# A change to a kernel

A Trainium2 kernel in raw Bass for eight cores. Each change is traced through the code before it is run; then its result is given, and at the end why.

## The inputs

From the reference program:

~~~python
kernel_name = 'mk_conv_seq_d4_conv_nhwc256_r4_e3513c'
~~~

The reference program's inputs, by name, type and shape, before any split over the cores:

~~~text
x: float32 [8, 56, 56, 64]
L0_conv_w_theta: float32 [64, 32]
L0_conv_b_theta: float32 [32]
L0_conv_w_phi: float32 [64, 32]
L0_conv_b_phi: float32 [32]
L0_conv_w_g: float32 [64, 32]
L0_conv_b_g: float32 [32]
L0_conv_w_out: float32 [32, 64]
L0_conv_b_out: float32 [64]
L1_conv_Wq: float32 [64, 64]
L1_conv_Wk: float32 [64, 64]
L1_conv_Wv1: float32 [64, 64]
L1_conv_Wv2: float32 [64, 64]
L1_conv_Wo: float32 [64, 64]
L1_conv_W1: float32 [64, 128]
L1_conv_b1: float32 [128]
L1_conv_W2: float32 [128, 64]
L1_conv_b2: float32 [64]
L1_conv_g_agg: float32 [64]
L1_conv_be_agg: float32 [64]
L1_conv_g_out: float32 [64]
L1_conv_be_out: float32 [64]
L2_conv_wqkv1: float32 [384, 64]
L2_conv_a1: float32 [1, 16]
L2_conv_g1: float32 [64]
L2_conv_b1: float32 [64]
L2_conv_wqkv2: float32 [384, 64]
L2_conv_a2: float32 [1, 16]
L2_conv_g2: float32 [64]
L2_conv_b2: float32 [64]
L2_conv_wqkv3: float32 [384, 64]
L2_conv_a3: float32 [1, 16]
L2_conv_g3: float32 [64]
L2_conv_b3: float32 [64]
L2_conv_wqkv4: float32 [384, 64]
L2_conv_a4: float32 [1, 16]
L2_conv_g4: float32 [64]
L2_conv_b4: float32 [64]
L2_conv_proj_w: float32 [64, 320]
L2_conv_proj_b: float32 [64]
L2_conv_gp: float32 [64]
L2_conv_bp: float32 [64]
L2_conv_edge_skel: int32 [2, 49]
L2_conv_edge_cay: int32 [2, 120]
L3_conv_w1: float32 [2, 8, 8, 8]
L3_conv_b1: float32 [2, 8, 8]
L3_conv_w2: float32 [2, 8, 8, 8]
L3_conv_b2: float32 [2, 8, 8]
~~~

## The kernel

This version passes the check below. Parts that the changes do not touch are left out, as marked.

~~~python
from contextlib import ExitStack
import numpy as np
import concourse.bass as bass
from concourse import mybir
F32 = mybir.dt.float32
BF16 = mybir.dt.bfloat16
ALU = mybir.AluOpType
ACT = mybir.ActivationFunctionType
AX = mybir.AxisListType
CORES = 8
B, H, W, C = 1, 56, 56, 64
N = H * W
P = 128
def on_chip(nc, ctx, signals, stage):
    def buffer(name, shape, dt=F32):
        return ctx.enter_context(nc.sbuf_tensor(f"{stage}_{name}", shape, dt))
    def semaphore(name):
        return signals.enter_context(nc.semaphore(f"{stage}_{name}"))
    return buffer, semaphore, ctx.enter_context(nc.psum_tensor(f"{stage}_banks", [P, 8, 512], F32))
def shifted(ap, offset, dims):
    return bass.AP(ap.tensor, ap.offset + offset, [list(ap.ap[0])] + [list(d) for d in dims])
def wait_for(engine, signal, value):
    if value > 0:
        engine.wait_ge(signal, value)
X_FIRST = 8
X_PARTS = (2, 4)
def load_rows(queue, dst, x, first, rest):
    ROW, NT = 64, H // 2
# ... lines 29 to 35 left out
def nonlocal_stage(nc, signals, x, w_theta, b_theta, w_phi, b_phi, w_g, b_g, w_out, b_out, identity, ident, tokens, later):
    D = w_theta.shape[1]
    A = D + 1
    TT = 2 * W
    NT = N // TT
    ROW = 64
    NQ = 8 * W
    QC = N // NQ
    PER = NQ // TT
    KT = [P] * (N // P) + [N % P]
    NK = len(KT)
    PAIRS = (NK + 1) // 2
    UNITS = QC * PAIRS
    G = 15
# ... lines 50 to 73 left out
    OWNER = {"T": "act", "P": "act", "G": "act", "A": "dve", "R": "act", "Y": "dve"}
# ... lines 75 to 82 left out
    with ExitStack() as ctx:
        sb, sem, ps = on_chip(nc, ctx, signals, "nl")
# ... lines 85 to 100 left out
        ident_in, w_in, wg_in, wo_in = sem("ident_in"), sem("w_in"), sem("wg_in"), sem("wo_in")
        cleared, ones_made, made, ident_b_made, warm_ready = sem("cleared"), sem("ones_made"), sem("made"), sem("ident_b_made"), sem("warm_ready")
        x_first, x_rest = sem("x_first"), sem("x_rest")
        side_mm, act_out, dve_out = sem("side_mm"), sem("act_out"), sem("dve_out")
        nmax_step, nmax_ready = sem("nmax_step"), sem("nmax_ready")
        score_mm, probs_ready, pv_done = sem("score_mm"), sem("probs_ready"), sem("pv_done")
        y_ready, rec_ready, out_ready = sem("y_ready"), sem("rec_ready"), sem("out_ready")
        out_of = {"act": act_out, "dve": dve_out}
        block = ctx.enter_context(nc.Block())
# ... lines 110 to 113 left out
        def _(sp):
            load_rows(sp, x_in, x, x_first, x_rest)
            load_later(sp)
        @block.tensor
        def _(pe):
            on_bank = {}
            def free(bank):
                if bank in on_bank:
                    e, count = emptied(on_bank[bank])
                    pe.wait_ge(out_of[e], count)
# ... lines 124 to 212 left out
            at = len(early)
# ... lines 214 to 227 left out
        def _(act):
            act.dma_start(ident[:, :], identity).then_inc(ident_in, 16)
            for t, w, v in ((w4[THETA], w_theta, b_theta), (w4[PHI], w_phi, b_phi)):
                act.dma_start(t[0:C, :, :], w.unsqueeze(1).broadcast_to([C, 4, D])).then_inc(w_in, 16)
                act.dma_start(t[C:C + 1, :, :], v.unsqueeze(0).unsqueeze(0).broadcast_to([1, 4, D])).then_inc(w_in, 16)
            act.wait_ge(cleared, 2)
            act.dma_start(wg[0:C, 0:D], w_g).then_inc(wg_in, 16)
            act.dma_start(wg[C:C + 1, 0:D], b_g.unsqueeze(0)).then_inc(wg_in, 16)
            for r in (0, 64):
                act.dma_start(wo[r:r + D, 0:C], w_out).then_inc(wo_in, 16)
                act.dma_start(wo[r + D:r + A, 0:C], b_out.unsqueeze(0)).then_inc(wo_in, 16)
            act.preload_act_table_set("natural_log_exp_and_others")
            def side_job(n):
# ... lines 241 to 252 left out
                if what == "G" and m == 0:
                    act.activation(g[:, 0:G, :], bank[:, 0:G * A].rearrange("p (m a) -> p m a", a=A), ACT.Copy).then_inc(act_out, 1)
                if what == "G" and m == 1:
                    act.activation(g[:, G:NK - 1, :], bank[:, 0:(NK - 1 - G) * A].rearrange("p (m a) -> p m a", a=A), ACT.Copy)
                    act.activation(g[0:KT[-1], NK - 1, :], bank[0:KT[-1], (NK - 1 - G) * A:(NK - G) * A], ACT.Copy).then_inc(act_out, 1)
            for n in range(len(early)):
                side_job(n)
            at = len(early)
            for n in range(UNITS + 1):
                if n < UNITS:
                    c, u = n // PAIRS, n % PAIRS
                    for m in pair(u):
# ... lines 265 to 268 left out
                        act.activation(probs[0:KT[m], i % 4, :], ps[0:KT[m], S_BANKS[i % 3], 0:NQ], ACT.Exp).then_inc(probs_ready, 1)
                if n:
                    for _ in beside[n - 1]:
                        side_job(at)
                        at += 1
            for _ in beside[UNITS]:
                side_job(at)
                at += 1
        @block.vector
        def _(dve):
# ... lines 279 to 285 left out
            dve.memset(wg[C:C + 1, D:A], 1.0).then_inc(made, 1)
            dve.memset(wo[D:A, C:C + 1], 1.0).then_inc(made, 1)
            dve.memset(wo[64 + D:64 + A, C:C + 1], 1.0).then_inc(made, 1)
            dve.wait_ge(ident_in, 16)
            dve.tensor_copy(ident_b[:, :], ident[:, :]).then_inc(ident_b_made, 1)
            def side_job(n):
                what, m = JOBS[n]
                if what == "A":
# ... lines 294 to 301 left out
            def maxima(c):
# ... lines 303 to 305 left out
                for n in range(PIECES):
                    dve.wait_ge(nmax_step, c * STEPS + 2 * n + 1)
                    ins = dve.tensor_copy(nmax_cols[:, :, :, n], rest.unsqueeze(2).broadcast_to([TT, PER, 2]))
                    if n == PIECES - 1:
                        ins.then_inc(nmax_ready, 1)
                        break
                    ins.then_inc(nmax_step, 1)
                    dve.wait_ge(nmax_step, c * STEPS + 2 * n + 2)
                    dve.tensor_tensor(left[:, n, :], rest, nmax_cols[:, :, 0, n], ALU.subtract).then_inc(nmax_step, 1)
                    rest = left[:, n, :]
            def sums_out(c):
                dve.wait_ge(pv_done, (c + 1) * PAIRS)
                for r in (0, 64):
                    ins = dve.tensor_copy(y[r:r + A, c % 2, :, 0:W], ps[r:r + A, 6 + c % 2, 0:NQ].rearrange("p (r w) -> p r w", w=W))
                ins.then_inc(y_ready, 1)
            def tokens_out(c, n):
# ... lines 322 to 326 left out
                dve.tensor_tensor(o[:, ts, :], pt[:, :, 0:C], rec[:, ts].unsqueeze(2).broadcast_to([P, PER, C]), ALU.mult).then_inc(dve_out, 1)
# ... lines 328 to 331 left out
            at = len(early)
            for n in range(UNITS + 1):
# ... lines 334 to 337 left out
                for _ in beside[n]:
                    side_job(at)
                    at += 1
        @block.gpsimd
        def _(pool):
            pool.memset(xT[C:C + 1, :], 1.0).then_inc(ones_made, 1)
            pool.wait_ge(ones_made, 1)
            clear_later(pool)
def triangle_stage(nc, signals, tokens, turned_or_nodes, k):
    HEADS, DK = 8, 8
    HH = HEADS // 2
    ROW = 64
    TT = 2 * ROW
    NT = H // 2
    CH = 8 * W
    NC = N // CH
    JP = 64
    PAD = JP * W
    GR = 4
    IIS = H // GR
    UI = 8
    NU = H // UI
    WB = 3
    SC = IIS * W
# ... lines 362 to 369 stand in the diff
    TL = 4
    NTL = W // TL
    TURNS = [[], [0], [1], [2, 3], [4, 5]] + [[tl] for tl in range(6, NTL)] + [[]]
    SUM_BANK, V2_BANK = 5, 7
    V_BANKS, S_BANKS = (0, 1, 6, 7), (2, 3, 4, 5)
    FIRST_T_BANKS = (0, 1, 4, 5)
    GROUPS = H // 4
    EPS = 1e-5
    T2 = NT // 2
    HALVES = [slice(0, T2), slice(T2, NT)]
    GT = T2 // 2
    FT = [(t, min(t + 4, h.stop)) for h in HALVES for t in range(h.start, h.stop, 4)]
    FT_HALF = len(FT) // 2
    K_BY = ["dve" if c % 2 == 0 else "act" for c in range(NC)]
    ident, smask, wk, wq, wv, wo, w1, w2, b1c, rows, ones = (k[n] for n in ("ident", "smask", "wk", "wq", "wv", "wo", "w1", "w2", "b1c", "rows", "ones"))
    with ExitStack() as ctx:
        sb, sem, ps = on_chip(nc, ctx, signals, "tri")
        x_t = tokens
        third = turned_or_nodes
        xT = third[:, :]
        S = sb("S", [P, HH, JP, W])
# ... lines 391 to 397 stand in the diff
        qT = v1s_[:, DK + V1S:DK + V1S + PAD]
        v1p, v2s = sb("v1p", [P, H, HH * DK]), sb("v2s", [P, HH, DK, W])
        stat = sb("stat", [P, 4, NT])
        km = area[:, 0:HH * N].rearrange("p (h n) -> p h n", h=HH)
        wv_ = area[:, 2 * TURNED:2 * TURNED + WB * WV].rearrange("p (b i d l) -> p b i d l", b=WB, i=UI, d=DH)
# ... lines 403 to 416 stand in the diff
        pads_cleared, v1s_cleared, woz_made = sem("pads_cleared"), sem("v1s_cleared"), sem("woz_made")
        prep_mm, prep_act, prep_dve, x_twice = sem("prep_mm"), sem("prep_act"), sem("prep_dve"), sem("x_twice")
        max_mm, max_out, max_step, less_ready = sem("max_mm"), sem("max_out"), sem("max_step"), sem("less_ready")
        s_mm, exp_done = sem("s_mm"), sem("exp_done")
        t_mm, t_act, t_dve, v1s_done = sem("t_mm"), sem("t_act"), sem("t_dve"), sem("v1s_done")
        dve_unit, pool_unit, used, v2_ready = sem("dve_unit"), sem("pool_unit"), sem("used"), sem("v2_ready")
        sum_mm, log_done, guessed, newton, rsum_done, half_done = (sem(n) for n in ("sum_mm", "log_done", "guessed", "newton", "rsum_done", "half_done"))
        wo_mm, wo_out, y_mm, ln = sem("wo_mm"), sem("wo_out"), sem("y_mm"), sem("ln")
# ... lines 425 to 430 stand in the diff
        for c in range(NC):
            PREP += [("K", c), ("Q", c)] + [("V", c // 2 - 1)] * (c % 2 == 0 and c > 0)
        FIRST_V = len(PREP)
        PREP += [("V", c) for c in range(3, NC)]
        BESIDE = {("max", 4): 3, ("max", 9): 4, ("exp", 4): 5, ("exp", 9): 6}
        PREP_BANK = [(V_BANKS + S_BANKS)[n % 8] if n < FIRST_V else V_BANKS[(n - FIRST_V) % 4] for n in range(len(PREP))]
        PREP_BY = {"T": lambda c: "act", "K": lambda c: K_BY[c], "Q": lambda c: "act" if K_BY[c] == "dve" else "dve", "V": lambda c: "act"}
        PREP_AT = {job: n for n, job in enumerate(PREP)}
# ... lines 439 to 442 left out
        ALL_V = sum(PREP_BY[w](c) == "act" for w, c in PREP)
        def turned_by(p, tl):
            return "dve" if p == 0 and tl % 2 else "act"
        t_by = {"act": t_act, "dve": t_dve}
        def taken_turns(p, tl, e):
            return sum(turned_by(q, t) == e for q in range(p + 1) for t in range(NTL if q < p else tl + 1))
        def t_bank(p, tl):
            return FIRST_T_BANKS[tl % 4] if p == 0 else tl % 2
# ... lines 451 to 459 stand in the diff
        def buffer_before(p, u):
            e, count = made_units(p, u)
            depth = WB if e == "dve" else POOL_WB
            return [q * UNITS + v + 1 for q in range(HH) for v in range(UNITS) if made_units(q, v) == (e, count - depth)]
        def s_bank(t, b):
# ... lines 465 to 470 stand in the diff
                e, count = prepared(n)
                pe.wait_ge(prep_by[e], count)
            on_bank = {}
            def prepare(n):
                what, c = PREP[n]
                if PREP_BANK[n] in on_bank:
                    emptied(on_bank[PREP_BANK[n]])
                on_bank[PREP_BANK[n]] = n
# ... lines 479 to 489 left out
                if what == "V":
                    pe.wait_ge(x_twice, NC)
                    for m in range(8):
                        n_ = 8 * c + m
                        for v in range(2):
                            x_j = shifted(xT[C * v:C * v + C, :], n_ * W, [[1, JP]]) if v == 0 else shifted(xT[C * v:C * v + C, :], n_, [[W, JP]])
                            mm = pe.matmul(pt[64 * v:64 * v + JP, m * C:(m + 1) * C], x_j, wv[C * v:C * v + C, 0:C], start=True, stop=True)
                mm.then_inc(prep_mm, 1)
            def score_tiles(t):
                for step in range(2):
                    for b in range(2):
                        for s in range(2):
                            j, r = 4 * t + 2 * b + step, 32 * (2 * b + s)
                            mm = pe.matmul(ps[64 * s:64 * s + JP, s_bank(t, b), step * HW:(step + 1) * HW].rearrange("p (h l) -> p h l", l=W),
                                           shifted(qT[r:r + 32, :], j, [[W, JP]]), km[r:r + 32, :, j * W:(j + 1) * W], start=True, stop=True)
# ... lines 505 to 510 left out
            for t in range(GROUPS):
# ... lines 512 to 516 left out
            for t in range(GROUPS):
                if t < 2:
                    pe.wait_ge(max_out, GROUPS - 1 + t)
# ... lines 520 to 523 left out
                    prepare(PREP_AT["V", BESIDE["exp", t]])
            def transposes(p, tls):
                if p == 0:
                    pe.wait_ge(exp_done, GROUPS)
                ring = len(FIRST_T_BANKS) if p == 0 else 2
                for tl in tls:
                    if tl >= ring:
                        e = turned_by(p, tl - ring)
                        pe.wait_ge(t_by[e], taken_turns(p, tl - ring, e))
# ... lines 533 to 552 stand in the diff
                for u in range(UNITS):
                    dh, ub = u // NU, u % NU
                    if ub == 0:
# ... lines 556 to 562 stand in the diff
                    products = buffer_of(p, u)
                    for r in range(2):
                        ii = 2 * ub + r
                        for d in range(DH):
                            for g in range(GR):
                                at = DK + dh * V1S + ((GR * ii + g) * DH + d) * PITCH - (DH * dh + d)
                                mm = pe.matmul(ps[32 * g:32 * g + 2 * DK, out_bank(p, ii // 7), (ii % 7) * W:(ii % 7 + 1) * W],
                                               v1s_[:, at:at + 2 * DK], products[:, GR * r + g, d, :], start=(dh == 0 and ii % 7 == 0 and d == 0), stop=(dh == 1 and ii % 7 == 6 and d == DH - 1))
                    mm.then_inc(used, 1)
            pe.wait_ge(half_done, 2 * HH)
            pe.wait_ge(woz_made, 1 + GR)
            for n in range(4):
                hf, gp = n // 2, n % 2
                if n >= 2:
                    pe.wait_ge(wo_out, n - 1)
                for p in range(HH):
                    for m in range(2):
                        mm = pe.matmul(ps[64 * m:64 * m + C, n % 2, 0:HC], woz[:, 2 * gp + m, p, :], A[p][:, hf * HC:(hf + 1) * HC], start=(p == 0), stop=(p == HH - 1))
# ... lines 581 to 614 left out
        def scaled_copy(engine, e, dst, src, scale):
            return engine.activation(dst, src, ACT.Copy, scale=scale) if e == "act" else engine.tensor_scalar(dst, src, scale, None, ALU.mult)
        def plain_copy(engine, e, dst, src):
            return engine.activation(dst, src, ACT.Copy) if e == "act" else engine.tensor_copy(dst, src)
        def keys_queries(engine, e, values_out=None):
            for n, (what, c) in enumerate(PREP[:FIRST_V]):
                pt, cols = ps[:, PREP_BANK[n], :], slice(c * CH, (c + 1) * CH)
                if what == "T" and e == "act":
                    engine.wait_ge(prep_mm, n + 1)
                    engine.activation(xT[0:C, cols].rearrange("p (r w) -> p r w", w=W), pt[0:C, :].rearrange("p (r w) -> p r w", w=ROW)[:, :, 0:W], ACT.Copy).then_inc(prep_act, 1)
                if what == "T" and e == "dve":
                    engine.wait_ge(prep_act, prepared(n)[1])
                    engine.tensor_copy(xT[C:2 * C, cols], xT[0:C, cols]).then_inc(x_twice, 1)
                if what == "V" and e == "act":
                    values_out(n)
                if what in "KQ" and PREP_BY[what](c) == e:
                    engine.wait_ge(prep_mm, n + 1)
                    if what == "K":
                        for m in range(HH):
                            ins = scaled_copy(engine, e, km[:, slot(m), cols], pt[:, 0:CH], smask[:, m:m + 1])
                    else:
                        ins = plain_copy(engine, e, qT[:, cols], pt[:, 0:CH])
                    ins.then_inc(prep_by[e], 1)
# ... lines 638 to 644 stand in the diff
            def values_out(n):
                c, pt = PREP[n][1], ps[:, PREP_BANK[n], :]
                act.wait_ge(prep_mm, n + 1)
                for s in range(2):
                    rows, cs = slice(64 * s, 64 * s + 64), slice(HH * DK * s, HH * DK * (s + 1))
                    act.activation(v1p[rows, 8 * c:8 * c + 8, :], pt[0:64, :].rearrange("p (i c) -> p i c", c=C)[:, :, cs], ACT.Copy)
                    ins = act.activation(v2s[rows, :, :, 8 * c:8 * c + 8].rearrange("p h d l -> p (h d) l"), pt[64:128, :].rearrange("p (l c) -> p c l", c=C)[:, cs, :], ACT.Copy)
                ins.then_inc(prep_act, 1)
            keys_queries(act, "act", values_out)
            for c in (3, 4):
                values_out(PREP_AT["V", c])
            for t in range(GROUPS):
                act.wait_ge(less_ready, t + 1)
                act.activation(S[:, :, 4 * t:4 * t + 4, :], S[:, :, 4 * t:4 * t + 4, :], ACT.Exp).then_inc(exp_done, 1)
                if ("exp", t) in BESIDE:
                    values_out(PREP_AT["V", BESIDE["exp", t]])
            def values_spread(p, dh):
                if p:
                    act.wait_ge(used, (p - 1) * UNITS + (dh + 1) * NU)
                else:
                    act.wait_ge(v1s_cleared, dh + 1)
                for s in range(2):
                    rows = slice(64 * s, 64 * s + 64)
                    ins = act.activation(shifted(v1s[dh][rows, :], s * DK, [[DH * PITCH, H], [PITCH, DH]]), v1p[rows, :, p * DK + DH * dh:p * DK + DH * dh + DH], ACT.Copy)
# ... lines 669 to 681 stand in the diff
                        turns_out(act, "act", p, tl)
            def zeros_round_wo():
                act.wait_ge(v1s_done, 2 * HH)
                act.activation(woz.rearrange("p g h c -> p (g h c)").rearrange("p (n q) -> p n q", q=P), ident[:, :].unsqueeze(1).broadcast_to([P, GR * HH * C // P, P]), ACT.Copy, scale=0.0).then_inc(woz_made, 1)
                act.wait_ge(woz_made, 1)
                for g in range(GR):
                    act.activation(woz[32 * g:32 * g + 32, g, :, :], wo[32 * g:32 * g + 32, :, :], ACT.Copy).then_inc(woz_made, 1)
            turns(0)
            values_near(0)
            values_spread(0, 0)
            for p in range(HH):
                if p:
                    values_spread(p, 0)
# ... lines 695 to 701 stand in the diff
                hf, gp = n // 2, n % 2
                act.wait_ge(wo_mm, n + 1)
                for m in range(2):
                    ins = act.activation(shifted(yT[0:C, :], (2 * gp + m + hf * (IIS // 2) * GR) * ROW, [[GR * ROW, IIS // 2], [1, W]]),
                                         ps[64 * m:64 * m + C, n % 2, 0:HC].rearrange("p (i l) -> p i l", l=W), ACT.Copy)
                ins.then_inc(wo_out, 1)
            def squares(h, n, half_):
                act.wait_ge(centred, 2 * n + half_ + 1)
                act.activation(t1[:, HALVES[half_], :], h[:, HALVES[half_], :], ACT.Square).then_inc(squared, 1)
            def reciprocal_roots(n, half_):
                ts = HALVES[half_]
                act.wait_ge(var_ready, 2 * n + half_ + 1)
                act.activation(stat[:, 3, ts], stat[:, 2, ts], ACT.Ln).then_inc(log_ready, 1)
                act.wait_ge(log_ready, 2 * n + half_ + 1)
                act.activation(stat[:, 3, ts], stat[:, 3, ts], ACT.Exp, scale=-0.5).then_inc(rstd_ready, 1)
# ... lines 717 to 729 left out
                    act.activation(hT[0:C, a * TT:b * TT], ps[0:C, c % 2, 0:(b - a) * TT], ACT.Copy).then_inc(hT_out, 1)
                    if c > cs[0]:
                        hidden_out(c - 1)
                hidden_out(cs[-1])
            for h_ in range(2):
                squares(h2, 1, h_)
                reciprocal_roots(1, h_)
        def weighted(engine, p, u, values):
# ... lines 738 to 744 stand in the diff
        def _(pool):
            pool.memset(qT[:, N:PAD], 0.0).then_inc(pads_cleared, 1)
            pool.memset(S[:, :, H:JP, :], 0.0).then_inc(pads_cleared, 1)
            pool.memset(v1s_[:, 0:DK + V1S], 0.0).then_inc(v1s_cleared, 1)
            pool.wait_ge(s_mm, GROUPS)
# ... lines 750 to 758 stand in the diff
            def maxima():
                for t in range(GROUPS):
                    dve.wait_ge(max_mm, t + 1)
                    if t == 0:
                        dve.tensor_copy(mx[:, :, :, :], group(t)).then_inc(max_out, 1)
                        continue
                    dve.wait_ge(max_out, t)
                    dve.tensor_tensor(mx[:, :, :, :], group(t), mx[:, :, :, :], ALU.max).then_inc(max_out, 1)
                dve.wait_ge(max_out, GROUPS)
                dve.tensor_tensor(mx[:, 0, :, :], mx[:, 0, :, :], mx[:, 1, :, :], ALU.max).then_inc(max_step, 1)
                dve.wait_ge(max_step, 1)
                dve.tensor_tensor(mx[:, 0, 0, :], mx[:, 0, 0, :], mx[:, 0, 1, :], ALU.max).then_inc(max_step, 1)
            def less_maxima():
                dve.wait_ge(max_step, 2)
                for t in range(GROUPS):
                    dve.wait_ge(s_mm, t + 1)
                    to = S[:, :, 4 * t:4 * t + 4, :].rearrange("p h (b j) l -> p b j h l", b=2)
                    most = mx[:, 0, 0, :].rearrange("p (h l) -> p h l", h=HH).unsqueeze(1).unsqueeze(1).broadcast_to([P, 2, 2, HH, W])
# ... lines 777 to 789 stand in the diff
            for tl in range(NTL):
                if turned_by(0, tl) == "dve":
# ... lines 792 to 804 stand in the diff
                    if u == NEWTON_AT:
                        reciprocals(p)
            for f in range(2):
                heads_out(HH - 1, f)
            steps = 0
            def step(ins):
                nonlocal steps
                ins.then_inc(ln, 1)
                steps += 1
            def spread(src, dst, half_):
# ... lines 815 to 818 left out
                step(dve.tensor_scalar(stat[:, 1, ts], stat[:, 0, ts], -1.0 / C, None, ALU.mult))
                dve.wait_ge(ln, steps)
                dve.tensor_tensor(dst[:, ts, :], src[:, ts, :], stat[:, 1, ts].unsqueeze(2).broadcast_to([P, T2, C]), ALU.add).then_inc(centred, 1)
            def variance(half_, n):
# ... lines 823 to 826 left out
                dve.tensor_scalar(stat[:, 2, ts], stat[:, 0, ts], 1.0 / C, EPS, ALU.mult, ALU.add).then_inc(var_ready, 1)
            def scaled(src, dst, gain, half_, n):
# ... lines 829 to 831 left out
                step(dve.scalar_tensor_tensor(t, v, -0.5, rstd, ALU.mult, ALU.mult))
                dve.wait_ge(ln, steps)
                step(dve.tensor_tensor(t, t, rstd, ALU.mult))
                dve.wait_ge(ln, steps)
                step(dve.scalar_tensor_tensor(rstd, t, 1.5, rstd, ALU.add, ALU.mult))
                dve.wait_ge(ln, steps)
                step(dve.tensor_tensor(src[:, ts, :], src[:, ts, :], stat[:, 3, ts].unsqueeze(2).broadcast_to([P, T2, C]), ALU.mult))
                dve.wait_ge(ln, steps)
                step(dve.tensor_tensor(src[:, ts, :], src[:, ts, :], rows[:, gain, :].unsqueeze(1).broadcast_to([P, T2, C]), ALU.mult))
                dve.wait_ge(ln, steps)
                return dve.tensor_tensor(dst, src[:, ts, :], rows[:, gain + 1, :].unsqueeze(1).broadcast_to([P, T2, C]), ALU.add)
# ... lines 843 to 854 left out
            for half_, ts in enumerate(HALVES):
                dve.wait_ge(h_ready, half_ + 1)
                step(dve.tensor_tensor(t0[:, ts, :], h1[:, ts, :], rows[:, 0, :].unsqueeze(1).broadcast_to([P, T2, C]), ALU.add))
# ... lines 858 to 867 left out
def triangle_constants(nc, ctx, signals, a, nodes):
    DK, HH, GR = 8, 4, 4
    SCALE = 1.0 / float(DK) ** 0.5
    buffer = lambda name, shape: ctx.enter_context(nc.sbuf_tensor(f"tri_{name}", shape, F32))
    sem = lambda name: signals.enter_context(nc.semaphore(f"tri_{name}"))
    k = {"mask": buffer("mask", [P, 2 * HH]), "smask": buffer("smask", [P, HH]),
         "wo": buffer("wo", [P, HH, C]), "w2": buffer("w2", [2 * C, C]), "b1c": buffer("b1c", [P, 1]),
         "rows": buffer("rows", [P, 5, C]), "ones": buffer("ones", [P, 32])}
# ... lines 876 to 878 left out
    loaded, cleared, made = sem("loaded"), sem("cleared"), sem("made")
    w = lambda name: a["L1_conv_" + name]
    CLEARED = 5
    LOADS = 5 + 6 + 2 * GR + 3 + 2 * 2
    def load(queue):
# ... lines 884 to 886 left out
        plain += [(k["w1"][0:C, :], w("W1")), (k["w2"][:, :], w("W2")), (k["b1c"][:, :], w("b1").unsqueeze(1))]
# ... lines 888 to 890 left out
        for g in range(GR):
            for s in range(2):
                r = 32 * g + DK * s
                plain.append((k["wo"][r:r + DK, :, :], w("Wo")[s * HH * DK:(s + 1) * HH * DK, :].rearrange("(p d) c -> d p c", d=DK)))
        for n_, name in enumerate(("b2", "g_agg", "be_agg", "g_out", "be_out")):
            for r in ((0, P),) if n_ < 3 else ((0, W), (64, W)):
                plain.append((k["rows"][r[0]:r[0] + r[1], n_, :], w(name).unsqueeze(0).broadcast_to([r[1], C])))
# ... lines 898 to 905 left out
    def make(dve):
        dve.memset(k["ones"][:, :], 0.0).then_inc(made, 1)
# ... lines 908 to 912 left out
        dve.tensor_tensor(k["smask"][:, :], k["mask"][:, 0:HH], k["mask"][:, HH:2 * HH], ALU.add).then_inc(made, 1)
# ... lines 914 to 916 left out
def graph_stage(nc, signals, nodes, tokens, ident, k_):
    L = 4
    HEADS, DH = 8, 8
# ... lines 920 to 922 left out
    ES = k_["edges"]
    E = [ES[l % 2] for l in range(L)]
# ... lines 925 to 929 left out
    GT = 7
    NG = T2 // GT
    PAIRS = T2 // 2
# ... lines 933 to 955 left out
    with ExitStack() as ctx:
        sb, sem, ps = on_chip(nc, ctx, signals, "gat")
# ... lines 958 to 974 left out
        cleared = sem("cleared")
        spare_rows_zero = sem("spare_rows_zero")
        x_new = sem("x_new")
        xg_mm, xg_out, z_mm, az_done, expz_done, lnz_done, z_done, s_mm = (sem(n) for n in ("xg_mm", "xg_out", "z_mm", "az_done", "expz_done", "lnz_done", "z_done", "s_mm"))
        smax_done, s_sub, s_exp = sem("smax_done"), sem("s_sub"), sem("s_exp")
        turn_mm, proj_mm, xT_out, v2_out, acc_done = (sem(n) for n in ("turn_mm", "proj_mm", "xT_out", "v2_out", "acc_done"))
        st_mm, st_out, sig_mm, sig_done, v2g_mm, msg_done, agg_mm, agg_done = (
            sem(n) for n in ("st_mm", "st_out", "sig_mm", "sig_done", "v2g_mm", "msg_done", "agg_mm", "agg_done"))
        ln, root, sq_done, cent, var_ready, rstd_ready, normed, gained = (
            sem(n) for n in ("ln", "root", "sq_done", "cent", "var_ready", "rstd_ready", "normed", "gained"))
        block = ctx.enter_context(nc.Block())
# ... lines 986 to 989 left out
        def _(pe):
# ... lines 991 to 1077 left out
            def back(l, k):
# ... lines 1079 to 1091 left out
                def values(n):
                    gr, u = n // 2, n % 2
                    wait(msg_done, lk * 2 * NG + max(n - 1, 0)) if n >= 2 else wait(msg_done, lk * 2 * NG)
                    pe.matmul(ps[0:E[l], 2 + n % 2, 0:GT * C], gat[g][1][:, u * E[l]:(u + 1) * E[l]], v2[:, k, GT * gr:GT * gr + GT, :], start=True, stop=True).then_inc(v2g_mm, 1)
                def sums(n):
# ... lines 1097 to 1123 left out
        def _(act):
# ... lines 1125 to 1130 left out
            def scores_by_edge(l, k):
# ... lines 1132 to 1134 left out
                for j, (s_, t0, nt, nq) in enumerate(TURNS[l]):
                    act.wait_ge(st_mm, turned + j + 1)
                    act.activation(shifted(sT[0:E[l], k, 0, 0, :], (4 * s_ * TJ[g] + t0) * 16, [[8, 2 * nt], [TJ[g] * 16, nq], [1, HEADS]]),
                                   ps[0:E[l], 7, 0:2 * nt * P].rearrange("p (m g h) -> p m g h", g=4, h=32)[:, :, 0:nq, 0:HEADS], ACT.Copy).then_inc(st_out, 1)
            def front(l, k):
                base = before(NJ, l, k)
                sbase = before(NS, l, k)
                def score_exp(s_):
                    act.wait_ge(s_sub, sbase + s_ + 1)
                    act.activation(se[:, k, s_, 0:CW[l]], se[:, k, s_, 0:CW[l]], ACT.Exp).then_inc(s_exp, 1)
                done = 0
                for n in range(NJ[l] + 1):
                    if n:
                        t = az[:, (n - 1) % ZB, 0:cw(l, n - 1)]
                        act.wait_ge(az_done, base + n)
                        act.activation(t, t, ACT.Exp, scale=-1.0).then_inc(expz_done, 1)
# ... lines 1151 to 1155 left out
                    if n:
                        act.wait_ge(expz_done, base + n)
                        act.activation(t, t, ACT.Ln, bias=one[:, 0:1]).then_inc(lnz_done, 1)
# ... lines 1159 to 1171 left out
            def reciprocal_root(n, k):
                nonlocal roots
                act.wait_ge(var_ready, n + 1)
                act.activation(stat[:, k, 3, :], stat[:, k, 2, :], ACT.Ln).then_inc(root, 1)
                roots += 1
                act.wait_ge(root, roots)
                act.activation(stat[:, k, 3, :], stat[:, k, 3, :], ACT.Exp, scale=-0.5).then_inc(rstd_ready, 1)
# ... lines 1179 to 1195 left out
        def _(pool):
            def row(n):
                return rows[:, n, :].unsqueeze(1).broadcast_to([P, T2, C])
            def layer_norm_end(n, k, gain):
                beside = k and n < LK - 1
                pool.wait_ge(cent, n + 1)
                if beside:
                    pool.tensor_tensor(sq[:, :, :], yn[:, k, :, :], yn[:, k, :, :], ALU.mult).then_inc(sq_done, 1)
                pool.tensor_tensor(X[:, k, :, :], yn[:, k, :, :], row(gain), ALU.mult).then_inc(gained, 1)
                if beside:
                    pool.wait_ge(var_ready, n + 1)
                    pool.tensor_tensor(stat[:, k, 3, :], stat[:, k, 2, :], half[:, :], ALU.pow).then_inc(rstd_ready, 1)
                pool.wait_ge(normed, n + 1)
                pool.tensor_tensor(X[:, k, :, :], X[:, k, :, :], row(gain + 1), ALU.add).then_inc(x_new, 1)
            for l in range(L):
                for k in range(STREAMS):
                    layer_norm_end(l * STREAMS + k, k, 2 * l)
        @block.vector
        def _(dve):
# ... lines 1215 to 1221 left out
            def front(l, k):
# ... lines 1223 to 1233 left out
                def less_maxima(s_):
# ... lines 1235 to 1239 left out
                    dve.tensor_tensor(se[:, k, s_, 0:CW[l]].rearrange("p (m e) -> p m e", e=E[l]), pt,
                                      smax[:, k, s_, 0:m].unsqueeze(2).broadcast_to([P, m, E[l]]), ALU.subtract).then_inc(s_sub, 1)
# ... lines 1242 to 1266 left out
            def norm_centre(k, n):
# ... lines 1268 to 1272 left out
                dve.tensor_scalar(stat[:, k, 1, :], stat[:, k, 0, :], -1.0 / C, None, ALU.mult).then_inc(ln, 1)
# ... lines 1274 to 1276 left out
            def norm_spread(k, n):
# ... lines 1278 to 1282 left out
                dve.tensor_scalar(stat[:, k, 2, :], stat[:, k, 0, :], 1.0 / C, EPS, ALU.mult, ALU.add).then_inc(var_ready, 1)
            def step(ins):
                nonlocal steps
                ins.then_inc(ln, 1)
                steps += 1
                dve.wait_ge(ln, steps)
            def newton(k):
# ... lines 1290 to 1293 left out
            def norm_scaled(k, n):
# ... lines 1295 to 1298 left out
                dve.tensor_tensor(X[:, k, :, :], X[:, k, :, :], each(k, 3), ALU.mult).then_inc(normed, 1)
# ... lines 1300 to 1305 left out
            def back(l, k):
                lk = l * STREAMS + k
                nonlocal steps
                def messages(n):
# ... lines 1310 to 1318 left out
                    dve.tensor_tensor(msg[0:E[l], n % 2, :, :].rearrange("p t (h d) -> p t h d", d=DH),
                                      ps[0:E[l], 2 + n % 2, 0:GT * C].rearrange("p (t h d) -> p t h d", h=HEADS, d=DH), s_, ALU.mult).then_inc(msg_done, 1)
                def sums_out(gr):
                    dve.wait_ge(agg_mm, lk * 2 * NG + 2 * gr + 2)
                    r = rs[:, GT * HEADS * gr:GT * HEADS * (gr + 1)].unsqueeze(2).broadcast_to([P, GT * HEADS, DH])
                    ins = dve.tensor_tensor(y[:, GT * gr:GT * gr + GT, :].rearrange("p t (h d) -> p (t h) d", d=DH),
                                            ps[:, 4 + gr % 2, 0:GT * C].rearrange("p (n d) -> p n d", d=DH), r, ALU.mult)
                    ins.then_inc(agg_done, 1)
# ... lines 1327 to 1353 left out
            for k in range(STREAMS):
# ... lines 1355 to 1361 left out
                dve.tensor_tensor(y[:, :, :], acc[:, k, :, :], rows[:, 2 * L, :].unsqueeze(1).broadcast_to([P, T2, C]), ALU.add).then_inc(ln, 1)
# ... lines 1363 to 1369 left out
def graph_constants(nc, ctx, signals, a):
    L, BETA, J = 4, 0.8, W + 7
    T2 = H // 4
    edges = (a["L2_conv_edge_skel"], a["L2_conv_edge_cay"])
    ES = [e.shape[1] for e in edges]
    buffer = lambda name, shape, dt=F32: ctx.enter_context(nc.sbuf_tensor(f"gat_{name}", shape, dt))
    sem = lambda name: signals.enter_context(nc.semaphore(f"gat_{name}"))
# ... lines 1377 to 1379 left out
    loaded, cleared, chained = sem("loaded"), sem("loads_cleared"), sem("chained")
    CLEARED, LOADS = 10, 2 * L + 3 + 4 + 5 + 2 + 4
    def later(ctx):
# ... lines 1383 to 1408 left out
        def make(dve):
# ... lines 1410 to 1412 left out
            def step(ins):
                nonlocal steps
                ins.then_inc(chained, 1)
# ... lines 1416 to 1434 left out
KW, KH = W // 2 + 1, H // 2 + 1
DFT_PARTS = [("w_real", KW), ("w_imag", KW), ("h_real", KH), ("h_imag", KH), ("back_h_real", H), ("back_h_imag", H), ("back_w", 64)]
def fourier_constants(nc, ctx, signals, a):
    D = 2 * C
    buffer = lambda name, shape: ctx.enter_context(nc.sbuf_tensor(f"fft_{name}", shape, F32))
    sem = lambda name: signals.enter_context(nc.semaphore(f"fft_{name}"))
    k = {"tab": buffer("tab", [P, sum(n for _, n in DFT_PARTS)]), "w": [buffer("w1", [P, D]), buffer("w2", [P, D])], "b": [buffer("b1", [P, 1]), buffer("b2", [P, 1])]}
    loaded, cleared = sem("loaded"), sem("rows_cleared")
    LOADS = 5
    def later(tokens):
# ... lines 1445 to 1448 left out
        def clear(pool):
            pool.memset(tokens[:, H // 2:, :], 0.0).then_inc(cleared, 1)
# ... lines 1451 to 1457 left out
def fourier_stage(nc, signals, x, ident, k, out):
    LAMBDA = 0.01
    T, ROW = 32, 64
# ... lines 1461 to 1464 left out
    BANKS = 8
    GT = 7
# ... lines 1467 to 1479 left out
    with ExitStack() as ctx:
        sb, sem, ps = on_chip(nc, ctx, signals, "fft")
        Z = sb("Z", [P, C, KW])
        S = sb("S", [P, KW, KH])
# ... lines 1484 to 1488 left out
        Y = sb("Y", [P, H // 2, C])
        cleared, mm_done, stored = sem("cleared"), sem("mm_done"), sem("stored")
        out_by = {e: sem(f"{e}_out") for e in ("act", "dve")}
        clipped, shrunk = sem("clipped"), sem("shrunk")
        block = ctx.enter_context(nc.Block())
        tabs = lambda name, rows=slice(0, P): tab[rows, TAB[name]]
        @block.sync
        def _(sp):
            image = out[0].rearrange("(t u) w c -> u w t c", u=2)
            for j in range(LAST):
                sp.wait_ge(out_by["dve"], copied("dve", FIRST["back_w"] + j + 1))
                for u in range(2):
                    ts = slice(GT * j, GT * j + GT)
                    sp.dma_start(image[u, :, ts, :], Y[ROW * u:ROW * u + W, ts, :]).then_inc(stored, 16)
            sp.wait_ge(stored, 16 * 2 * LAST)
        @block.tensor
        def _(pe):
# ... lines 1506 to 1515 left out
            for j in range(4):
                at = bank("along_w", j)
# ... lines 1518 to 1524 left out
            for j in range(2):
                at = bank("along_h", j)
# ... lines 1527 to 1536 left out
            for j in range(4):
                at = bank("turn", j)
# ... lines 1539 to 1544 left out
            for j in range(8):
                at = bank("back_h", j)
# ... lines 1547 to 1551 left out
            for j in range(LAST):
                at = bank("back_w", j)
# ... lines 1554 to 1557 left out
        def copies(engine, e, copy):
            for name, j in [(name, j) for name, count in STAGE for j in range(count)]:
# ... lines 1560 to 1562 left out
                engine.wait_ge(mm_done, job + 1)
                at = ps[:, job % BANKS, :]
# ... lines 1565 to 1570 left out
                if name == "turn":
                    m = min(8, KW - 8 * j)
                    if j == 0:
                        engine.wait_ge(cleared, 2)
# ... lines 1575 to 1577 left out
                if name == "dense1":
                    engine.activation(S1[:, cols], at[:, 0:HALF[j]], ACT.Relu, bias=bd[0][:, 0:1]).then_inc(out_by[e], 1)
                if name == "dense2":
                    v = S2[:, :, :].rearrange("p a b -> p (a b)")[:, cols]
                    c = clip[:, j, 0:HALF[j]]
                    engine.tensor_scalar(v, at[:, 0:HALF[j]], bd[1][:, 0:1], None, ALU.add).then_inc(out_by[e], 1)
                    engine.wait_ge(out_by[e], copied(e, job + 1))
                    engine.tensor_scalar(c, v, LAMBDA, -LAMBDA, ALU.min, ALU.max).then_inc(clipped, 1)
                    engine.wait_ge(clipped, j + 1)
                    engine.tensor_tensor(v, v, c, ALU.subtract).then_inc(shrunk, 1)
# ... lines 1588 to 1592 left out
        def _(act):
            copies(act, "act", lambda to, src: act.activation(to, src, ACT.Copy).then_inc(out_by["act"], 1))
        @block.vector
        def _(dve):
            copies(dve, "dve", lambda to, src: dve.tensor_copy(to, src).then_inc(out_by["dve"], 1))
        @block.gpsimd
        def _(pool):
            pool.memset(turned[:, :, :], 0.0).then_inc(cleared, 1)
            pool.wait_ge(cleared, 1)
            pool.memset(V[:, :, :], 0.0).then_inc(cleared, 1)
def dft_tables():
# ... lines 1604 to 1619 left out
    at = 0
# ... lines 1621 to 1690 left out
~~~

## The check

Each version is built for the chip and then run in the instruction-level simulator with its race detector on. The run must end, and the outputs must be finite and agree with the reference within bounds. A version can fail by a data race, a semaphore race, a deadlock, NaN or inf, wrong values, a read of memory that it has not written, or a refusal by the build. The simulator fills memory that was never written with NaN and refuses most reads of bytes that still belong to an earlier tile.

## Change 1, to the kernel above

~~~diff
--- before.py
+++ after.py
@@ -362,8 +362,9 @@
     HC = SC // 2
     HW = HH * W
     UNITS = 2 * NU
-    POOL_UNITS, POOL_WB = (2, 5, 9, 12), 2
-    OWNER = ["pool" if u in POOL_UNITS else "dve" for u in range(UNITS)]
+    POOL_UNITS, POOL_WB = [(2, 5, 9, 12)] + [(2, 4, 7, 9, 12)] * (HH - 1), 2
+    OWNER = ["pool" if u in POOL_UNITS[p] else "dve" for p in range(HH) for u in range(UNITS)]
+    BY_DMA = (2, 3)
     NEWTON_AT = 7
     DH = DK // 2
     PITCH = 2 * DK
@@ -391,7 +392,10 @@
         mx = sb("mx", [P, 2, 2, HW])
         TURNED, WV = N, UI * DH * W
         area = sb("area", [P, max(2 * TURNED + WB * WV, HH * N)])
-        E = area[:, 0:2 * TURNED].rearrange("p (b i l) -> p b i l", b=2, l=W)
+        behind = S[:, :, :, :].rearrange("p a j l -> p (a j l)")
+        slot = lambda p: HH - 1 - p
+        in_slot = lambda p: behind[:, slot(p) * JP * W:(slot(p) + 1) * JP * W]
+        E = [at.rearrange("p (i l) -> p i l", l=W) for at in (area[:, 0:TURNED], area[:, TURNED:2 * TURNED], in_slot(0)[:, 0:N], area[:, 0:TURNED])]
         V1S = H * DH * PITCH
         v1s_ = sb("v1s", [P, DK + 2 * V1S])
         v1s = [v1s_[:, DK + b * V1S:DK + (b + 1) * V1S] for b in range(2)]
@@ -403,14 +407,12 @@
         pool_wv = third.rearrange("p (b i d l) -> p b i d l", b=POOL_WB, i=UI, d=DH)
         v2_near = ps[:, V2_BANK, 0:DK * W].rearrange("p (d l) -> p d l", l=W)
         sums = ps[:, SUM_BANK:SUM_BANK + 2, 0:HC]
-        slot = lambda p: HH - 1 - p
-        A = [S[:, slot(p), 0:IIS, :].rearrange("p j l -> p (j l)") for p in range(HH)]
-        rsum = [S[:, slot(p), IIS:2 * IIS, :].rearrange("p j l -> p (j l)").rearrange("p (f n) -> p f n", f=2) for p in range(HH)]
-        guess = [S[:, slot(p), 2 * IIS:3 * IIS, :].rearrange("p j l -> p (j l)").rearrange("p (f n) -> p f n", f=2) for p in range(HH)]
+        A = [in_slot(1)[:, p * SC:(p + 1) * SC] for p in range(HH)]
+        rsum = mx[:, :, :, :].rearrange("p a b x -> p (a b x)")[:, 0:SC].rearrange("p (f n) -> p f n", f=2)
+        guess = area[:, 2 * TURNED + WB * WV:2 * TURNED + WB * WV + SC].rearrange("p (f n) -> p f n", f=2)
         woz = v1p[:, :, :].rearrange("p i c -> p (i c)")[:, 0:GR * HH * C].rearrange("p (g h c) -> p g h c", g=GR, h=HH)
         yT = area[:, 0:H * ROW]
         hT = third
-        behind = S[:, :, :, :].rearrange("p a j l -> p (a j l)")
         hid = behind[:, 0:NT * TT]
         t0, t1, h1, h2 = (behind[:, NT * TT + n * NT * C:NT * TT + (n + 1) * NT * C].rearrange("p (t c) -> p t c", c=C) for n in range(4))
         X = third.rearrange("p (k n t c) -> p k n t c", k=2, n=2, c=C)[:, :, 0]
@@ -425,6 +427,8 @@
         centred, squared, var_ready, log_ready, rstd_ready = (sem(n) for n in ("centred", "squared", "var_ready", "log_ready", "rstd_ready"))
         h_ready, hT_mm, hT_out, hid_mm, hid_out, f_mm, out_ready = (sem(n) for n in (
             "h_ready", "hT_mm", "hT_out", "hid_mm", "hid_out", "f_mm", "out_ready"))
+        e_out, e_in = ({p: sem(f"e_{way}{p}") for p in BY_DMA} for way in ("out", "in"))
+        scratch = {p: nc.dram_tensor(f"tri_turned{p}", (2, JP, JP, W), F32, kind="Internal").ap() for p in BY_DMA}
         block = ctx.enter_context(nc.Block())
         PADS = 2
         PREP = [("T", c) for c in range(NC)]
@@ -451,9 +455,15 @@
         def out_bank(p, f):
             return 2 + (2 * p + f) % 3
         unit_by = {"dve": dve_unit, "pool": pool_unit}
+        def wait_turned(engine, p):
+            if p in BY_DMA:
+                engine.wait_ge(e_in[p], 2 * 16)
+                return
+            for e in ("act", "dve"):
+                engine.wait_ge(t_by[e], taken_turns(p, NTL - 1, e))
         def made_units(p, u):
-            e = OWNER[u]
-            return e, p * OWNER.count(e) + OWNER[:u + 1].count(e)
+            n = p * UNITS + u
+            return OWNER[n], OWNER[:n + 1].count(OWNER[n])
         def buffer_of(p, u):
             e, count = made_units(p, u)
             return wv_[:, (count - 1) % WB, :, :, :] if e == "dve" else pool_wv[:, (count - 1) % POOL_WB, :, :, :]
@@ -465,6 +475,20 @@
             return S_BANKS[2 * (t % 2) + b]
         def group(t):
             return ps[:, S_BANKS[2 * (t % 2)]:S_BANKS[2 * (t % 2)] + 2, 0:2 * HW].rearrange("p b (j x) -> p b j x", j=2)
+        @block.sync
+        def _(sp):
+            sp.wait_ge(exp_done, GROUPS)
+            for p in BY_DMA:
+                for s in range(2):
+                    sp.dma_start(scratch[p][s].rearrange("i j l -> i (j l)"), in_slot(p)[64 * s:64 * s + 64, :]).then_inc(e_out[p], 16)
+            for p in BY_DMA:
+                sp.wait_ge(e_out[p], 2 * 16)
+                if p == BY_DMA[0]:
+                    wait_turned(sp, 0)
+                else:
+                    sp.wait_ge(used, (p - 2) * UNITS)
+                for s in range(2):
+                    sp.dma_start(E[p][64 * s:64 * s + 64, :, :], scratch[p][s, 0:H].rearrange("i j l -> j i l")).then_inc(e_in[p], 16)
         @block.tensor
         def _(pe):
             def emptied(n):
@@ -533,20 +557,17 @@
                     for m in range(TL):
                         mm = pe.transpose(ps[0:JP, t_bank(p, tl), m * P:(m + 1) * P], shifted(S[:, slot(p), 0, :], TL * tl + m, [[W, JP]]), ident[:, :])
                     mm.then_inc(t_mm, 1)
-            def all_turned(p):
-                for e in ("act", "dve"):
-                    pe.wait_ge(t_by[e], taken_turns(p, NTL - 1, e))
             def sums_over_j(p):
                 if p:
                     pe.wait_ge(rsum_done, p)
                 for hf in range(2):
                     for g in range(GR):
-                        mm = pe.matmul(ps[32 * g:32 * g + 32, SUM_BANK + hf, 0:HC], ones[:, :], shifted(E[:, p % 2, 0, :], (hf * (IIS // 2) * GR + g) * W, [[GR * W, IIS // 2], [1, W]]), start=True, stop=True)
+                        mm = pe.matmul(ps[32 * g:32 * g + 32, SUM_BANK + hf, 0:HC], ones[:, :], shifted(E[p][:, 0, :], (hf * (IIS // 2) * GR + g) * W, [[GR * W, IIS // 2], [1, W]]), start=True, stop=True)
                 mm.then_inc(sum_mm, 1)
             emptied(len(PREP) - 1)
             transposes(0, range(NTL))
             for p in range(HH):
-                all_turned(p)
+                wait_turned(pe, p)
                 sums_over_j(p)
                 if p >= 2:
                     pe.wait_ge(half_done, 2 * (p - 2) + 2)
@@ -556,7 +577,7 @@
                         pe.wait_ge(v1s_done, 2 * p + dh + 1)
                     if p and dh == 0 and 2 * ub + 1 == 7:
                         pe.wait_ge(half_done, 2 * (p - 1) + 1)
-                    if p + 1 < HH:
+                    if p + 1 < HH and p + 1 not in BY_DMA:
                         transposes(p + 1, TURNS[u])
                     e, count = made_units(p, u)
                     pe.wait_ge(unit_by[e], count)
@@ -638,7 +659,7 @@
         def turns_out(engine, e, p, tl):
             engine.wait_ge(t_mm, p * NTL + tl + 1)
             for s in range(2):
-                ins = plain_copy(engine, e, E[64 * s:64 * s + 64, p % 2, :, TL * tl:TL * tl + TL], ps[0:JP, t_bank(p, tl), :].rearrange("p (l s n) -> p s n l", l=TL, s=2)[:, s, 0:H, :])
+                ins = plain_copy(engine, e, E[p][64 * s:64 * s + 64, :, TL * tl:TL * tl + TL], ps[0:JP, t_bank(p, tl), :].rearrange("p (l s n) -> p s n l", l=TL, s=2)[:, s, 0:H, :])
             ins.then_inc(t_by[e], 1)
         @block.scalar
         def _(act):
@@ -669,13 +690,13 @@
                 ins.then_inc(v1s_done, 1)
             def values_near(p):
                 if p:
-                    act.wait_ge(dve_unit, p * OWNER.count("dve"))
+                    act.wait_ge(dve_unit, OWNER[:p * UNITS].count("dve"))
                 act.activation(v2_near, v2s[:, p, :, :], ACT.Copy).then_inc(v2_ready, 1)
             def first_guess(p):
                 act.wait_ge(sum_mm, p + 1)
-                act.activation(guess[p], sums, ACT.Ln).then_inc(log_done, 1)
+                act.activation(guess, sums, ACT.Ln).then_inc(log_done, 1)
                 act.wait_ge(log_done, p + 1)
-                act.activation(guess[p], guess[p], ACT.Exp, scale=-1.0).then_inc(guessed, 1)
+                act.activation(guess, guess, ACT.Exp, scale=-1.0).then_inc(guessed, 1)
             def turns(p):
                 for tl in range(NTL):
                     if turned_by(p, tl) == "act":
@@ -695,7 +716,7 @@
                     values_near(p)
                 first_guess(p)
                 values_spread(p, 1)
-                if p + 1 < HH:
+                if p + 1 < HH and p + 1 not in BY_DMA:
                     turns(p + 1)
             zeros_round_wo()
             for n in range(4):
@@ -738,7 +759,7 @@
             dh, ub = u // NU, u % NU
             for at in buffer_before(p, u):
                 engine.wait_ge(used, at)
-            e = E[:, p % 2, UI * ub:UI * ub + UI, :].unsqueeze(2).broadcast_to([P, UI, DH, W])
+            e = E[p][:, UI * ub:UI * ub + UI, :].unsqueeze(2).broadcast_to([P, UI, DH, W])
             v = values[:, DH * dh:DH * dh + DH, :].unsqueeze(1).broadcast_to([P, UI, DH, W])
             return engine.tensor_tensor(buffer_of(p, u), e, v, ALU.mult)
         @block.gpsimd
@@ -750,9 +771,8 @@
             pool.memset(v1s_[:, DK + V1S:], 0.0).then_inc(v1s_cleared, 1)
             pool.wait_ge(prep_act, ALL_V)
             for p in range(HH):
-                for e in ("act", "dve"):
-                    pool.wait_ge(t_by[e], taken_turns(p, NTL - 1, e))
-                for u in POOL_UNITS:
+                wait_turned(pool, p)
+                for u in POOL_UNITS[p]:
                     weighted(pool, p, u, v2s[:, p, :, :]).then_inc(pool_unit, 1)
         @block.vector
         def _(dve):
@@ -777,13 +797,13 @@
                     dve.tensor_tensor(to, group(t).rearrange("p b j (h l) -> p b j h l", h=HH), most, ALU.subtract).then_inc(less_ready, 1)
             def reciprocals(p):
                 dve.wait_ge(guessed, p + 1)
-                dve.tensor_tensor(sums, sums, guess[p], ALU.mult).then_inc(newton, 1)
+                dve.tensor_tensor(sums, sums, guess, ALU.mult).then_inc(newton, 1)
                 dve.wait_ge(newton, p + 1)
-                dve.scalar_tensor_tensor(rsum[p], sums, 2.0, guess[p], ALU.subtract, ALU.mult).then_inc(rsum_done, 1)
+                dve.scalar_tensor_tensor(rsum, sums, 2.0, guess, ALU.subtract, ALU.mult).then_inc(rsum_done, 1)
             def heads_out(p, f):
                 dve.wait_ge(rsum_done, p + 1)
                 dve.wait_ge(used, p * UNITS + (UNITS if f else NU + 4))
-                dve.scalar_tensor_tensor(A[p][:, f * HC:(f + 1) * HC], ps[:, out_bank(p, f), 0:HC], -1.0, rsum[p][:, f, :], ALU.mult, ALU.mult).then_inc(half_done, 1)
+                dve.scalar_tensor_tensor(A[p][:, f * HC:(f + 1) * HC], ps[:, out_bank(p, f), 0:HC], -1.0, rsum[:, f, :], ALU.mult, ALU.mult).then_inc(half_done, 1)
             keys_queries(dve, "dve")
             maxima()
             less_maxima()
@@ -792,13 +812,12 @@
                     turns_out(dve, "dve", 0, tl)
             dve.wait_ge(prep_act, ALL_V)
             for p in range(HH):
+                wait_turned(dve, p)
                 if p:
                     heads_out(p - 1, 0)
-                for e in ("act", "dve"):
-                    dve.wait_ge(t_by[e], taken_turns(p, NTL - 1, e))
                 dve.wait_ge(v2_ready, p + 1)
                 for u in range(UNITS):
-                    if OWNER[u] == "dve":
+                    if OWNER[p * UNITS + u] == "dve":
                         weighted(dve, p, u, v2_near).then_inc(dve_unit, 1)
                     if u == 0 and p:
                         heads_out(p - 1, 1)
~~~

### Trace

1. Hunks in order.
 - Constants: `POOL_UNITS` becomes one tuple per p. `OWNER` becomes a flat list of HH*UNITS = 56. `BY_DMA = (2, 3)` is new.
 - Buffers: `behind` and `slot` move up, and `in_slot` is new. `E` becomes four views: area[0:3136], area[3136:6272], slot 3 of S, area[0:3136].
 - `A` moves to slot 2 of S. `rsum` becomes one view of `mx`, and `guess` one view of the tail of `area`.
 - Four semaphores (`e_out`, `e_in`) and two DRAM scratches appear.
 - `wait_turned` replaces `all_turned`, and `made_units` indexes the flat list.
 - A sync block is added with four store DMAs and four load DMAs.
 - PE, ACT, Pool and DVE use `E[p]`. Turns for p = 2, 3 are skipped on PE and ACT.
 - ACT's `values_near` count changes, and guess and rsum lose their index.
 - On DVE the turned wait moves ahead of `heads_out(p - 1, 0)`.

2. Sizes. N = 3136, SC = 784, HC = 392, WV = 8*4*56 = 1792, and a slot is 64*56 = 3584. `area` is max(6272 + 5376, 12544) = 12544 columns. guess covers 11648..12432, which fits. `mx` has 2*2*224 = 896 columns, against 784 for rsum. A covers 4*784 = 3136 of slot 2, or 7168..10304 of `behind`. E[2] covers 10752..13888, inside slot 3. SBUF does not grow.

3. Does the DMA give the same layout as the transposes? Scores put query row i on partition 64s+i, so S is [64s+i, slot, j, l]. The old path writes E[64s+j, i, l] for i < 56. The store is `scratch[p][s]` "i j l -> i (j l)" from 64 rows of 3584. The load is `scratch[p][s, 0:H].rearrange("i j l -> j i l")`, of shape [64, 56, 56], into `E[p][64 * s:64 * s + 64, :, :]`, also [64, 56, 56]. The partition is dim 0 on the SBUF side. The last dim is contiguous in 224-byte runs. That is 3584 runs over 16 engines, 224 each, far below the descriptor limit. There is no cast, so a sync queue may do it. The layout matches.

4. Are the padded j rows written? `pool.memset(S[:, :, H:JP, :], 0.0)` writes them. Exp covers 4t..4t+4 for t < 14, so j < 56 only. E rows 56..63 therefore come out zero, as the ones matmul needs. Queries i = 56..63 come from qT's cleared pad, so every source partition is written. SP's order after this memset runs through `exp_done`. That chain includes PE's score matmuls, which need the qT pad. PE's own pad wait is in lines left out, with `PADS = 2` naming both memsets. No printed line shows a gap.

5. SP's ordering. `sp.wait_ge(exp_done, GROUPS)` follows the last in-place Exp. Both stores of p=2 add 16 to `e_out[2]`, and SP waits 32, the full total, before it reads the scratch. p=3 has separate semaphores. The Trainium skill's page on DMA says only the full increment means landed data, and each wait here is for the sum of everything on its semaphore. `e_in[p]` also waits 2*16. No partial count is used.

6. E[2] overwrites slot 3, which transposes(0) read. `wait_turned(sp, 0)` waits t_act ≥ 7 and t_dve ≥ 7. Those copies follow every `t_mm` of p=0, so PE has finished the slot. No later write of A, guess or rsum enters slot 3.

7. E[3] overwrites E[0]. SP waits `used` ≥ (3-2)*14 = 14. Each used count follows PE's consumption of a unit, hence the DVE or Pool multiply that read E[0]. `sums_over_j(0)` precedes those matmuls on PE, whose matmuls complete in program order. E[1] at 3136 is not touched. Closed by `sp.wait_ge(used, (p - 2) * UNITS)`.

8. A in slot 2 against transposes(1). The first write is `heads_out(0, 0)` at p=1. DVE now runs `wait_turned(dve, 1)` first, for t_act ≥ 7+14 = 21 and t_dve ≥ 7, so the last transpose of slot 2 is done. Had the old order stayed, tile 13 could still be read. The moved line is exactly what protects this. The store DMAs read slots 1 and 0, away from A.

9. Does the earlier wait lock anything? TURNS has 5+8+1 = 14 entries, and tile 13 is issued at u=12 of p=0. That needs no DVE step after its p=0 units, which DVE has issued. PE first needs a `half_done` at p=1, u=3. For p=2, `e_in[2]` depends on exp and p=0 turns. For p=3, `e_in[3]` needs used 14. Neither needs a later DVE step. No cycle.

10. Single guess. ACT writes guess for p after `sum_mm` ≥ p+1. PE's sums for p wait `rsum_done` ≥ p, which follows both DVE reads of the previous guess. The old km bytes there were last read by the scores, before exp_done. Ordered.

11. Single rsum. For p=1, DVE issues heads_out(0,0), unit 0, heads_out(0,1), later units, then reciprocals(1) at u=7. Both readers precede the overwrite on DVE, and `dve.wait_ge(newton, p + 1)` ahead of it waits for a DVE multiply issued after both, whose increment covers them. The new value is read only after `dve.wait_ge(rsum_done, p + 1)`. The last `mx` read as maxima is in `less_maxima`, earlier on DVE. After p=3, heads_out(3,0) and (3,1) still see rsum of 3. It holds.

12. Counts with the new owners. DVE makes 10 units for p=0 and 9 for each later p. `values_near(1)` waits 10, p=2 waits 19, p=3 waits 28. Pool counts: p=0 gives 1..4, and p=1 unit 2 is count 5, waiting for count 3, which is unit 9, used ≥ 10. Last: p=3 unit 12 is count 19, waiting for count 17 at unit 7. At u=7 for p ≥ 1 DVE skips the multiply, but `if u == NEWTON_AT` is outside that test, so reciprocals still runs.

13. Output banks. p=0 uses 2, 3; p=1 uses 4, 2; p=2 uses 3, 4; p=3 uses 2, 3. Bank 2 at p=1 waits half_done ≥ 1. Bank 3 at p=2 waits 2, and bank 4 waits 3. Bank 2 at p=3 waits 4, and bank 3 waits 5. Late heads_out stays guarded. Banks 0 and 1 are idle after p=1, and `wait_turned(pe, 1)` shows them emptied before the wo matmuls.

14. Later overlaps. h1 is 7168..8960 and h2 is 8960..10752, so both cover A now. The old A[1] at 7168..7952 already lay under h1's first half, with hf=1 read at 7560..7952. The old A[2] lay under t0. The first writes of h1 and h2 are in lines left out. h2's overlap with A[2] and A[3] is new there, but the hidden lines cannot be judged. yT is written after `wo_mm`, after all reads of E[3] through half_done 8.

15. Operands. sums and the head outputs are the single PSUM input of their DVE instructions. SBUF partners start at partition 0. Pool touches SBUF only. Four more semaphores keep the printed total below the 256 on the core, of which some are reserved. Whether `kind="Internal"` is accepted is not printed.

16. Weighing. No fault was found. The riskiest access is A[0] written into slot 2 while transposes(1) may read it, closed by `wait_turned(dve, p)` ahead of `heads_out(p - 1, 0)`. Next is E[3] over E[0], closed by the used wait. The residue is the unseen first writes of h1/h2 and the unseen pad wait. The forecast is a pass.

Verdict before the run: it passes the check (chance of passing: 86 in 100).

### Result

The version passed the check. It also gave the right result on a Trainium2 chip.

## Why change 1 passed

A near version failed with a data race:

~~~text
RaceCondition: Single-core race (core 0)
WRITE(tri_S) without proper synchronization with prior op READ(tri_S) which is PE instruction #1697, but this WRITE is only synchronized with PE instructions through #1696.
Prior Instruction I-3950 :  PE Matmult wait:S[tri_t_act]>=18 out=[dt.float32@tri_banks_set:[[4096, 64], [1, 128]]] in=[dt.float32@ident_set:[[128, 128], [1, 128]], dt.float32@tri_S_set+7216:[[14336, 128], [56, 64]]] start_tensor_calc=True stop_tensor_calc=True is_transpose=True tile_size=(128, 64) tile_position=(0, 0) 
[cut]
~~~

From that version to this one:

~~~diff
--- before.py
+++ after.py
@@ -813,7 +813,7 @@
             dve.wait_ge(prep_act, ALL_V)
             for p in range(HH):
+                wait_turned(dve, p)
                 if p:
                     heads_out(p - 1, 0)
-                wait_turned(dve, p)
                 dve.wait_ge(v2_ready, p + 1)
                 for u in range(UNITS):
~~~

Change 1 puts `A` in slot 2 of `S`, columns 7168 to 10304, while `transposes(1, ...)` still reads slot 2 for turns 0 to 13. The first write there is `heads_out(0, 0)`. Its own wait on `used` is NU + 4 = 11, which covers units 0 to 10 only. PE issues turn 12 with unit 11 and turn 13 with unit 12, so that wait covers neither. The line that holds is `wait_turned(dve, p)` ahead of `heads_out(p - 1, 0)`: at p = 1 it waits for `t_act` 21 and `t_dve` 7, the copies of every turn, and each copy follows its transposes.

The near version had those two calls in the other order. Its message names a PE transpose that reads `tri_S` at 7216 = 7168 + 48, so turn 12, m = 0. Its wait `tri_t_act` >= 18 is 7 + 11, turn 10 emptied. The write was ordered through PE #1696, likely the last matmul of unit 10, and #1697 is that transpose. The writer is not printed, but the only write that the moved line newly covers is that of `heads_out(p - 1, 0)`, and slot 2 is still being transposed only when that call is `heads_out(0, 0)`.

Before the change `A[0]` lay in slot 3, whose transposes ended before p = 0's units, so the late wait was enough. The deciding rule comes from the code and the message: a write needs a wait, or a barrier, that covers another engine's last read of its bytes.

The trace in hindsight. The forecast was right. Step 8 decided it: it named the moved wait, recomputed as 21 and 7, and said the old order would leave a transpose of slot 2 unordered. It named only turn 13; the message shows turn 12 is exposed as well. Step 4 rested on PE's pad wait in left-out lines, step 14 on the unseen first writes of h1 and h2, and step 15 left `kind="Internal"` open and formed no semaphore total. The passing run settles these for this build: no race was reported, nothing unwritten was read, and the kernel built. The chip run also gave the right result.

To carry over. When a result buffer moves onto bytes that another engine still reads in a pipelined prologue for the next iteration, compare the count its first writer waits for with the unit at which the last such read is issued.
